# Completion tracking for the staged fp16 query/key parts between ScalarE, VectorE, the SP queue and DRAM

A Trainium2 kernel in raw Bass, reviewed for correctness before it was run.

## The reference

~~~python
import numpy as np
import jax
import jax.numpy as jnp
def _softmax(x, axis=-1):
    return jax.nn.softmax(x, axis=axis)
def _gelu(x):
    return jax.nn.gelu(x, approximate=True)
def _silu(x):
    return jax.nn.silu(x)
def _sigmoid(x):
    return jax.nn.sigmoid(x)
def _layernorm(x, axis=-1, eps=1e-05):
    m = jnp.mean(x, axis=axis, keepdims=True)
    v = jnp.var(x, axis=axis, keepdims=True)
    return (x - m) / jnp.sqrt(v + eps)
def _scatter_add(tgt, idx, src, axis=0):
    return tgt.at[idx].add(src)
def _segment_sum(src, seg, n):
    return jax.ops.segment_sum(src, seg, n)
kernel_name = 'mk_adaln_d2_jaxref_r8_84080a'
def setup_inputs(seed: int=0):
    np.random.seed(seed)
    _w = jnp.asarray
    def _L0_attn_setup():
        import jax, jax.numpy as jnp
        import numpy as np
        D_MODEL = 256
        NUM_HEADS = 16
        HEAD_DIM = D_MODEL // NUM_HEADS
        SCALE = HEAD_DIM ** (-0.5)
        ALPHA = 1.0
        key = jax.random.key(seed)
        ks = jax.random.split(key, 9)
        B, T = (2, 256)
        s = 0.02
        w = lambda k: jax.random.normal(k, (D_MODEL, D_MODEL), jnp.float32) * s
        b = lambda k: jax.random.normal(k, (D_MODEL,), jnp.float32) * s
        return {'x': jax.random.normal(ks[0], (B, T, D_MODEL), jnp.float32), 'q_w': w(ks[1]), 'q_b': b(ks[2]), 'k_w': w(ks[3]), 'k_b': b(ks[4]), 'v_w': w(ks[5]), 'v_b': b(ks[6]), 'o_w': w(ks[7]), 'o_b': b(ks[8])}
    _L0_attn_in = _L0_attn_setup()
    def _L0_ffn_setup():
        import jax, jax.numpy as jnp
        import numpy as np
        HIDDEN = 256
        INTER = 704
        B, S = (2, 256)
        def _ternary(key, shape):
            return jax.random.randint(key, shape, -1, 2).astype(jnp.float32)
        key = jax.random.key(seed)
        ks = jax.random.split(key, 7)
        x = jax.random.normal(ks[0], (B, S, HIDDEN), dtype=jnp.float32)
        gate_w = _ternary(ks[1], (INTER, HIDDEN))
        up_w = _ternary(ks[2], (INTER, HIDDEN))
        down_w = _ternary(ks[3], (HIDDEN, INTER))
        gate_s = jax.random.uniform(ks[4], (INTER,), minval=0.01, maxval=0.1, dtype=jnp.float32)
        up_s = jax.random.uniform(ks[5], (INTER,), minval=0.01, maxval=0.1, dtype=jnp.float32)
        down_s = jax.random.uniform(ks[6], (HIDDEN,), minval=0.01, maxval=0.1, dtype=jnp.float32)
        return {'x': x, 'gate_w': gate_w, 'up_w': up_w, 'down_w': down_w, 'gate_s': gate_s, 'up_s': up_s, 'down_s': down_s}
    _L0_ffn_in = _L0_ffn_setup()
    _L0_c = _w((lambda *s: np.random.randn(*s).astype(np.float32) * 0.05)(1, 256))
    _L0_wmod = _w((lambda *s: np.random.randn(*s).astype(np.float32) * 0.05)(256, 6 * 256) * 256 ** (-0.5))
    def _L1_attn_setup():
        import jax, jax.numpy as jnp
        import numpy as np
        EMBED_DIM = 256
        NUM_HEADS = 16
        HEAD_DIM = EMBED_DIM // NUM_HEADS
        SCALE = EMBED_DIM ** (-0.5)
        key = jax.random.key(seed)
        ks = jax.random.split(key, 9)
        d = EMBED_DIM
        s = 1.0 / np.sqrt(d)
        inp = {'x': jax.random.normal(ks[0], (2, 256, d), dtype=jnp.float32), 'wq': jax.random.uniform(ks[1], (d, d), jnp.float32, -s, s), 'bq': jnp.zeros((d,), jnp.float32), 'wk': jax.random.uniform(ks[2], (d, d), jnp.float32, -s, s), 'bk': jnp.zeros((d,), jnp.float32), 'wv': jax.random.uniform(ks[3], (d, d), jnp.float32, -s, s), 'bv': jnp.zeros((d,), jnp.float32), 'wo': jax.random.uniform(ks[4], (d, d), jnp.float32, -s, s), 'bo': jnp.zeros((d,), jnp.float32)}
        return inp
    _L1_attn_in = _L1_attn_setup()
    def _L1_ffn_setup():
        import jax, jax.numpy as jnp
        import numpy as np
        HIDDEN = 256
        N_EXPERTS = 8
        N_SHARED = 2
        TOP_K = 2
        MOE_FF = 176
        SHARED_FF = N_SHARED * MOE_FF
        SCALE = 2.5
        BATCH, SEQ = (2, 128)
        key = jax.random.key(seed)
        ks = jax.random.split(key, 8)
        s = 0.02
        return {'hidden_states': jax.random.normal(ks[0], (BATCH, SEQ, HIDDEN), jnp.float32), 'gate_w': jax.random.normal(ks[1], (N_EXPERTS, HIDDEN), jnp.float32) * s, 'shared_wg': jax.random.normal(ks[2], (SHARED_FF, HIDDEN), jnp.float32) * s, 'shared_wu': jax.random.normal(ks[3], (SHARED_FF, HIDDEN), jnp.float32) * s, 'shared_wd': jax.random.normal(ks[4], (HIDDEN, SHARED_FF), jnp.float32) * s, 'exp_wg': jax.random.normal(ks[5], (N_EXPERTS, MOE_FF, HIDDEN), jnp.float32) * s, 'exp_wu': jax.random.normal(ks[6], (N_EXPERTS, MOE_FF, HIDDEN), jnp.float32) * s, 'exp_wd': jax.random.normal(ks[7], (N_EXPERTS, HIDDEN, MOE_FF), jnp.float32) * s}
    _L1_ffn_in = _L1_ffn_setup()
    _L1_c = _w((lambda *s: np.random.randn(*s).astype(np.float32) * 0.05)(1, 256))
    _L1_wmod = _w((lambda *s: np.random.randn(*s).astype(np.float32) * 0.05)(256, 6 * 256) * 256 ** (-0.5))
    _d = {'L0_attn_x': _L0_attn_in['x'], 'L0_attn_q_w': _L0_attn_in['q_w'], 'L0_attn_q_b': _L0_attn_in['q_b'], 'L0_attn_k_w': _L0_attn_in['k_w'], 'L0_attn_k_b': _L0_attn_in['k_b'], 'L0_attn_v_w': _L0_attn_in['v_w'], 'L0_attn_v_b': _L0_attn_in['v_b'], 'L0_attn_o_w': _L0_attn_in['o_w'], 'L0_attn_o_b': _L0_attn_in['o_b'], 'L0_ffn_gate_w': _L0_ffn_in['gate_w'], 'L0_ffn_up_w': _L0_ffn_in['up_w'], 'L0_ffn_down_w': _L0_ffn_in['down_w'], 'L0_ffn_gate_s': _L0_ffn_in['gate_s'], 'L0_ffn_up_s': _L0_ffn_in['up_s'], 'L0_ffn_down_s': _L0_ffn_in['down_s'], 'L0_c': _L0_c, 'L0_wmod': _L0_wmod, 'L1_attn_wq': _L1_attn_in['wq'], 'L1_attn_bq': _L1_attn_in['bq'], 'L1_attn_wk': _L1_attn_in['wk'], 'L1_attn_bk': _L1_attn_in['bk'], 'L1_attn_wv': _L1_attn_in['wv'], 'L1_attn_bv': _L1_attn_in['bv'], 'L1_attn_wo': _L1_attn_in['wo'], 'L1_attn_bo': _L1_attn_in['bo'], 'L1_ffn_gate_w': _L1_ffn_in['gate_w'], 'L1_ffn_shared_wg': _L1_ffn_in['shared_wg'], 'L1_ffn_shared_wu': _L1_ffn_in['shared_wu'], 'L1_ffn_shared_wd': _L1_ffn_in['shared_wd'], 'L1_ffn_exp_wg': _L1_ffn_in['exp_wg'], 'L1_ffn_exp_wu': _L1_ffn_in['exp_wu'], 'L1_ffn_exp_wd': _L1_ffn_in['exp_wd'], 'L1_c': _L1_c, 'L1_wmod': _L1_wmod}
    _x0 = _d['L0_attn_x']
    _d['L0_attn_x'] = jax.random.normal(jax.random.fold_in(jax.random.key(seed), 1), (1, 2048, 256), dtype=_x0.dtype)
    del _x0
    return _d
def reference(L0_attn_x, L0_attn_q_w, L0_attn_q_b, L0_attn_k_w, L0_attn_k_b, L0_attn_v_w, L0_attn_v_b, L0_attn_o_w, L0_attn_o_b, L0_ffn_gate_w, L0_ffn_up_w, L0_ffn_down_w, L0_ffn_gate_s, L0_ffn_up_s, L0_ffn_down_s, L0_c, L0_wmod, L1_attn_wq, L1_attn_bq, L1_attn_wk, L1_attn_bk, L1_attn_wv, L1_attn_bv, L1_attn_wo, L1_attn_bo, L1_ffn_gate_w, L1_ffn_shared_wg, L1_ffn_shared_wu, L1_ffn_shared_wd, L1_ffn_exp_wg, L1_ffn_exp_wu, L1_ffn_exp_wd, L1_c, L1_wmod):
    def _L0_attn_ref(x, q_w, q_b, k_w, k_b, v_w, v_b, o_w, o_b):
        import jax, jax.numpy as jnp
        import numpy as np
        D_MODEL = 256
        NUM_HEADS = 16
        HEAD_DIM = D_MODEL // NUM_HEADS
        SCALE = HEAD_DIM ** (-0.5)
        ALPHA = 1.0
        B, T, D = x.shape
        H, HD = (NUM_HEADS, HEAD_DIM)
        def proj_split(w, bias):
            y = x @ w.T + bias
            return y.reshape(B, T, H, HD).transpose(0, 2, 1, 3).reshape(B * H, T, HD)
        Q = proj_split(q_w, q_b)
        K = proj_split(k_w, k_b)
        V = proj_split(v_w, v_b)
        S = jnp.einsum('hid,hjd->hij', K, Q) * SCALE
        idx = jnp.arange(T)
        delta = idx[:, None] - idx[None, :]
        decay = jnp.where(delta < 0, 0.0, -delta.astype(jnp.float32) ** ALPHA)
        S = jnp.where(delta < 0, -jnp.inf, S) + decay
        C = jax.nn.softmax(S, axis=-1)
        attn = jnp.einsum('hij,hjd->hid', C, V)
        attn = attn.reshape(B, H, T, HD).transpose(0, 2, 1, 3).reshape(B, T, D)
        return attn @ o_w.T + o_b
    def _L0_ffn_ref(x, gate_w, up_w, down_w, gate_s, up_s, down_s):
        import jax, jax.numpy as jnp
        import numpy as np
        HIDDEN = 256
        INTER = 704
        B, S = (2, 256)
        def _ternary(key, shape):
            return jax.random.randint(key, shape, -1, 2).astype(jnp.float32)
        b, s, h = x.shape
        xf = x.reshape(b * s, h)
        g = jnp.einsum('th,ih->ti', xf, gate_w) * gate_s
        u = jnp.einsum('th,ih->ti', xf, up_w) * up_s
        hdn = jax.nn.silu(g) * u
        out = jnp.einsum('ti,hi->th', hdn, down_w) * down_s
        return out.reshape(b, s, -1)
    def _L1_attn_ref(x, wq, bq, wk, bk, wv, bv, wo, bo):
        import jax, jax.numpy as jnp
        import numpy as np
        EMBED_DIM = 256
        NUM_HEADS = 16
        HEAD_DIM = EMBED_DIM // NUM_HEADS
        SCALE = EMBED_DIM ** (-0.5)
        b, t, d = x.shape
        h, hd = (NUM_HEADS, HEAD_DIM)
        q = (x @ wq + bq).reshape(b, t, h, hd).transpose(0, 2, 1, 3)
        k = (x @ wk + bk).reshape(b, t, h, hd).transpose(0, 2, 1, 3)
        v = (x @ wv + bv).reshape(b, t, h, hd).transpose(0, 2, 1, 3)
        scores = jnp.einsum('bhqd,bhkd->bhqk', q, k) * SCALE
        probs = jax.nn.softmax(scores, axis=-1)
        attn = jnp.einsum('bhqk,bhkd->bhqd', probs, v)
        attn = attn.transpose(0, 2, 1, 3).reshape(b, t, d)
        return attn @ wo + bo
    def _L1_ffn_ref(hidden_states, gate_w, shared_wg, shared_wu, shared_wd, exp_wg, exp_wu, exp_wd):
        import jax, jax.numpy as jnp
        import numpy as np
        HIDDEN = 256
        N_EXPERTS = 8
        N_SHARED = 2
        TOP_K = 2
        MOE_FF = 176
        SHARED_FF = N_SHARED * MOE_FF
        SCALE = 2.5
        BATCH, SEQ = (2, 128)
        B, S, D = hidden_states.shape
        T = B * S
        xf = hidden_states.reshape(T, D)
        scores = jax.nn.sigmoid(xf @ gate_w.T)
        topk_w, topk_idx = jax.lax.top_k(scores, TOP_K)
        topk_w = topk_w / (topk_w.sum(axis=-1, keepdims=True) + 1e-20)
        topk_w = topk_w * SCALE
        shared_out = jax.nn.silu(xf @ shared_wg.T) * (xf @ shared_wu.T) @ shared_wd.T
        h = jax.nn.silu(jnp.einsum('td,efd->etf', xf, exp_wg)) * jnp.einsum('td,efd->etf', xf, exp_wu)
        all_out = jnp.einsum('etf,edf->etd', h, exp_wd)
        picked = all_out[topk_idx, jnp.arange(T)[:, None]]
        routed_out = (topk_w[..., None] * picked).sum(axis=1)
        return (shared_out + routed_out).reshape(B, S, D)
    x = L0_attn_x
    mod = (_silu(L0_c) @ L0_wmod).reshape(L0_c.shape[0], 6, 1, -1)
    sa, ca, ga, sb, cb, gb = (mod[:, 0], mod[:, 1], mod[:, 2], mod[:, 3], mod[:, 4], mod[:, 5])
    ga = (2 * (ga >= 0) - 1) * jnp.maximum(jnp.abs(ga), 0.25)
    gb = (2 * (gb >= 0) - 1) * jnp.maximum(jnp.abs(gb), 0.25)
    h = _layernorm(x, axis=-1) * (1 + ca) + sa
    x = x + ga * _L0_attn_ref(h, L0_attn_q_w, L0_attn_q_b, L0_attn_k_w, L0_attn_k_b, L0_attn_v_w, L0_attn_v_b, L0_attn_o_w, L0_attn_o_b)
    h = _layernorm(x, axis=-1) * (1 + cb) + sb
    x = x + gb * _L0_ffn_ref(h, L0_ffn_gate_w, L0_ffn_up_w, L0_ffn_down_w, L0_ffn_gate_s, L0_ffn_up_s, L0_ffn_down_s)
    mod = (_silu(L1_c) @ L1_wmod).reshape(L1_c.shape[0], 6, 1, -1)
    sa, ca, ga, sb, cb, gb = (mod[:, 0], mod[:, 1], mod[:, 2], mod[:, 3], mod[:, 4], mod[:, 5])
    ga = (2 * (ga >= 0) - 1) * jnp.maximum(jnp.abs(ga), 0.25)
    gb = (2 * (gb >= 0) - 1) * jnp.maximum(jnp.abs(gb), 0.25)
    h = _layernorm(x, axis=-1) * (1 + ca) + sa
    x = x + ga * _L1_attn_ref(h, L1_attn_wq, L1_attn_bq, L1_attn_wk, L1_attn_bk, L1_attn_wv, L1_attn_bv, L1_attn_wo, L1_attn_bo)
    h = _layernorm(x, axis=-1) * (1 + cb) + sb
    x = x + gb * _L1_ffn_ref(h, L1_ffn_gate_w, L1_ffn_shared_wg, L1_ffn_shared_wu, L1_ffn_shared_wd, L1_ffn_exp_wg, L1_ffn_exp_wu, L1_ffn_exp_wd)
    return x
_drawn_inputs = setup_inputs
def setup_inputs(seed=0):
    import zlib
    import numpy as np
    out = dict(_drawn_inputs(seed))
    spreads = {'L1_attn_bq': (0.0, 0.8),
     'L1_attn_bk': (0.0, 0.8),
     'L1_attn_bv': (0.0, 0.504),
     'L1_attn_bo': (0.0, 0.334)}
    factors = {'L0_attn_q_w': 8.0,
     'L0_attn_q_b': 8.0,
     'L0_attn_k_w': 8.0,
     'L0_attn_k_b': 8.0,
     'L0_attn_v_w': 3.22,
     'L0_attn_v_b': 8.0,
     'L0_attn_o_w': 3.212,
     'L0_attn_o_b': 8.0,
     'L1_attn_wq': 8.0,
     'L1_attn_wk': 8.0,
     'L1_attn_wv': 8.0,
     'L1_attn_wo': 3.795,
     'L1_ffn_gate_w': 8.0,
     'L1_ffn_shared_wg': 8.0,
     'L1_ffn_shared_wu': 8.0,
     'L1_ffn_shared_wd': 8.0,
     'L1_ffn_exp_wg': 8.0,
     'L1_ffn_exp_wu': 8.0,
     'L1_ffn_exp_wd': 8.0}
    for name, (base, spread) in spreads.items():
        noise = np.random.default_rng([zlib.crc32(name.encode()), seed]).standard_normal(out[name].shape)
        drawn = base * np.exp(spread * noise) if base else spread * noise
        out[name] = jnp.asarray(drawn.astype(out[name].dtype))
    for name, factor in factors.items():
        out[name] = (out[name] * factor).astype(out[name].dtype)
    return out
~~~

## The kernel before

This version failed with a semaphore race:

~~~text
SemaphoreRace: Activation (I-14382) waits for semaphore $130 parts_stored >= 32, which can be met by SP (I-84) (incremented it to 16), SP (I-85) (incremented it to 32) and also by SP (I-87) (incremented it to 48), SP (I-88) (incremented it to 64): on hardware the wait may pass after either.
~~~

Parts that the change does not touch are left out, as marked.

~~~python
from contextlib import ExitStack
import numpy as np
import concourse.bass as bass
from concourse import mybir
F32 = mybir.dt.float32
F16 = mybir.dt.float16
BF16 = mybir.dt.bfloat16
ALU = mybir.AluOpType
ACT = mybir.ActivationFunctionType
AX = mybir.AxisListType
P = 128
T = 2048
D = 256
KD = D // P
NT = T // P
CH = 512
NCH = T // CH
TPC = CH // P
H = 16
HD = D // H
HG = 4
NG = H // HG
HP = HG // 2
NU = NCH * NG
GF = HG * HD
VW = HD + 1
ROW_PARTS = (0, 0, 1)
COL_PARTS = (0, 1, 0)
C0 = 2
M0 = C0 + HD * len(ROW_PARTS)
KM = M0
KS = M0 + 2
BIG = 2048.0
SCALES = (HD ** -0.5, D ** -0.5)
EPS = 1e-5
NE = 8
FE = 176
F0 = 704
F1 = NE * FE + 2 * FE
FS = (F0, F1)
NC = tuple(-(-f // P) for f in FS)
RC = NE * FE // P
NLAY = 2
CAUSAL = (True, False)
ROUTE = ((0, 3 * NT // 4), (3 * NT // 4, NT))
# ... lines 46 to 112 left out
def ffn0_walk():
# ... lines 114 to 120 left out
    def next_rows(tc):
        return [("qk", 1, tc, 0), ("qk", 1, tc, 1), ("keys", 1, tc)]
    for c in range(NC[0]):
        out.extend([("hid", 0, 0, c), tail(0, c)])
# ... lines 125 to 174 left out
def prologue_walk():
    out = [("cv",), ("st", 0, 0), ("nm", 0, 0), ("st", 0, 1), ("mod", 0), ("ln", 0, 0), ("nm", 0, 1), ("st", 0, 2)]
    out += [("qk", 0, 0, 0), ("qk", 0, 0, 1), ("keys", 0, 0), ("ln", 0, 1), ("gates", 0), ("wo", 0), ("v", 0, 0), ("nm", 0, 2)]
    out += [("st", 0, 3), ("rows", 0, 0), ("rows", 0, 1), ("rows", 0, 2), ("rows", 0, 3)]
    out += [("qk", 0, 1, 0), ("qk", 0, 1, 1), ("keys", 0, 1), ("ln", 0, 2), ("v", 0, 1), ("nm", 0, 3)]
    out += [("mod", 1), ("xb", 0, 0), ("xb", 0, 1), ("xb", 0, 2), ("xb", 0, 3)]
    out += [("qk", 0, 2, 0), ("qk", 0, 2, 1), ("keys", 0, 2), ("ln", 0, 3), ("v", 0, 2), ("gates", 1)]
    out += [("qk", 0, 3, 0), ("qk", 0, 3, 1), ("keys", 0, 3), ("v", 0, 3)]
    return out
def whole_walk():
# ... lines 185 to 187 left out
IN_SLOT = ("mod", "ln", "qk", "v", "max", "mt", "ft", "bt", "op", "hid", "dn", "we", "lg", "rw")
def adaln_two_layers(nc, a):
    ctx = ExitStack()
    with ctx:
        def sb(name, shape, dt=F32):
            return ctx.enter_context(nc.sbuf_tensor(name, shape, dt))
        def sem(name):
            return ctx.enter_context(nc.semaphore(name))
        KW = H // 2 * T // 2
# ... lines 197 to 204 left out
        w_row = sb("w_row", [P, KD, D])
        w_col = sb("w_col", [P, KD, D])
        w_v = sb("w_v", [P, KD, D])
        w_o = sb("w_o", [P, KD, D])
        b_row = sb("b_row", [P, KD])
        b_col = sb("b_col", [P, KD])
        b_v = sb("b_v", [P, D])
        b_o = sb("b_o", [P, D])
        out_sb = sb("out_sb", [P, CH])
        rden = sb("rden", [P, TPC, HG])
        mrow_t = sb("mrow_t", [P, CH], F16)
        mpart = sb("mpart", [P, NG, TPC * HG, NCH])
        mx = sb("mx", [P, TPC * HG])
        mp = sb("mp", [P, TPC * HG, 32], F16)
        ident = sb("ident", [P, P])
        identh = sb("identh", [P, P], F16)
        identb = sb("identb", [P, P], BF16)
        eye2 = sb("eye2", [P, 2, P], BF16)
        neg_m = sb("neg_m", [P, 2, P], BF16)
        neg_e = sb("neg_e", [P, 2, P], BF16)
        gab = sb("gab", [P, NLAY, 2 * D])
        modc = sb("modc", [P, NLAY, 8])
        stats = sb("stats", [P, TPC, 6])
        mv = sb("mv", [P, 2, TPC, 2])
        rstd = sb("rstd", [P, 2, TPC])
        vare = sb("vare", [P, TPC])
        half = sb("half", [P, TPC])
        c_sb = sb("c_sb", [P, 2 * KD])
        ce = sb("ce", [P, 2 * KD])
        cs = sb("cs", [P, 2 * KD])
        gate_s = sb("gate_s", [P, NC[0]])
        up_s = sb("up_s", [P, NC[0]])
        down_s = sb("down_s", [P, D])
        gate_w = sb("gate_w", [P, KD, NE])
        tri = sb("tri", [P, NE, NE])
        esel = sb("esel", [3 * NE, RC, P], BF16)
        keys = key_region[:, 0:KW].bitcast(F16).rearrange("p (h t) -> p h t", h=H // 2)
        v_sb = v_region[:, :].rearrange("p (t h c) -> p t h c", t=NT, h=H)
        rows = row_region[:, 0:NG * HP * CH // 2].bitcast(F16).rearrange("p (g h t) -> p g h t", g=NG, h=HP)
        attn_n = attn_region[:, 0:TPC * D].rearrange("p (t d) -> p t d", t=TPC)
        attn_t = attn_region[:, TPC * D:].rearrange("p (k t) -> p k t", k=KD)
        xh = attn_region[:, :].rearrange("p (b t d) -> p b t d", b=2, t=TPC)
        WM = KD * 6 * D
        wmod = [key_region[:, KW + y * WM:KW + (y + 1) * WM].rearrange("p (k n) -> p k n", k=KD) for y in range(NLAY)]
        stage0 = KW + 2 * NC[0] * CH
        SW = KD * CH
        stage = [key_region[:, stage0 + b * SW:stage0 + (b + 1) * SW].bitcast(F16).rearrange("p (f k t) -> p f k t", f=KD, k=2)
                 for b in range(2)]
        hid = [[key_region[:, o + b * n * CH:o + (b + 1) * n * CH].rearrange("p (c t) -> p c t", c=n) for b in range(2)]
               for o, n in zip((KW, 0), NC)]
        prob_words = probs[:, :, :, :].rearrange("p b h t -> p (b h t)")
        csb = prob_words[:, 0:2 * KD * P].rearrange("p (k n) -> p k n", k=2 * KD)
        gtmp = prob_words[:, 2 * KD * P:2 * KD * P + 4 * D].rearrange("p (k n) -> p k n", k=2)
        sil = [probs[:, 0, b, :] for b in range(2)]
        utmp = [probs[:, 0, 2 + b, :] for b in range(2)]
        wx = [probs[:, 1, 2 * b:2 * b + 2, :] for b in range(2)]
        down = [row_region[:, NG * HP * CH // 2:NG * HP * CH // 2 + NC[0] * D].rearrange("p (c d) -> p c d", c=NC[0]),
                v_region[:, 0:NC[1] * D].rearrange("p (c d) -> p c d", c=NC[1])]
        up_gate = [[ffn_w[:, i, 0:KD * FS[y]].rearrange("p (k f) -> p k f", k=KD) for i in range(2)]
                   for y in range(NLAY)]
        ro = [0]
        def take(n):
            ro[0] += n
            return row_region[:, ro[0] - n:ro[0]]
        r_s = take(NT * NE).rearrange("p (t e) -> p t e", t=NT)
        r_gt = take(NT * NE * NE).rearrange("p (t e f) -> p t e f", t=NT, e=NE)
        r_eq = take(NT * NE * NE).rearrange("p (t e f) -> p t e f", t=NT, e=NE)
        r_rank = take(NT * NE).rearrange("p (t e) -> p t e", t=NT)
        r_w = take(NT * NE).rearrange("p (t e) -> p t e", t=NT)
        r_sum = take(NT)
        r_inv = take(NT)
        r_lo = take(NT * NE).rearrange("p (t e) -> p t e", t=NT)
        r_p = take(NT * 3 * NE // 2).bitcast(BF16).rearrange("p (t k e) -> p t k e", t=NT, k=3)
        wT = take(T // 2).bitcast(BF16)
        psum = ctx.enter_context(nc.psum_tensor("psum", [P, 8, CH], F32))
        parts = nc.dram_tensor("parts", (2, 2, D, T), F16, kind="Internal").ap()
        s_x = [sem(f"x_loaded{tc}") for tc in range(NCH)]
        s_c = sem("c_loaded")
        s_ident = sem("identity_loaded")
        s_const = sem("constants_loaded")
        s_kc = sem("key_constants_loaded")
        s_wmod = [sem(f"modulation_weights_loaded{y}") for y in range(NLAY)]
        s_wattn = sem("attention_weights_loaded")
        s_wffn = sem("ffn_weights_loaded")
        s_wdown = sem("down_weights_loaded")
        s_dve = sem("vector_chain")
        s_pool = sem("gpsimd_chain")
        s_ce = sem("exp_c_done")
        s_cs = sem("silu_c_spread")
        s_modc = sem("shifts_and_scales_ready")
        s_mod = sem("gates_ready")
        s_wo = sem("output_weights_scaled")
        s_wd = sem("down_weights_scaled")
        s_xb = sem("output_bias_added")
        s_mv = sem("ln_stats_ready")
        s_rstd = sem("ln_rstd_ready")
        s_xh = sem("normed_ready")
        s_fill = [sem(f"slot_filled{b}") for b in range(2)]
        s_free = [sem(f"slot_drained{b}") for b in range(2)]
        s_h = sem("high_part_ready")
        s_part = sem("parts_stored")
        s_key = [sem(f"keys_loaded{q}") for q in range(NCH)]
        s_row = [sem(f"rows_loaded{g}") for g in range(NG)]
        s_mp = sem("max_parts_ready")
        s_mrow = sem("max_rows_placed")
        s_e = sem("scores_ready")
        s_p = sem("probs_ready")
        s_pv = sem("probs_used")
        s_oc = sem("attn_copied")
        s_g = sem("gate_product")
        s_sil = sem("silu_ready")
        s_ut = sem("routed_product_ready")
        s_rp = sem("router_parts_ready")
        s_out = sem("output_stored")
        walk = whole_walk()
        slot, nth, seen = {}, {}, {}
        for item in walk:
            if item[0] in IN_SLOT:
                slot[item] = len(slot)
            seen[item[0]] = seen.get(item[0], 0) + 1
            nth[item] = seen[item[0]]
        def filled(*item):
            return s_fill[slot[item] % 2], slot[item] // 2 + 1
        def drained(*item):
            return s_free[slot[item] % 2], slot[item] // 2 + 1
        def bank_of(item):
            return 3 + 2 * (slot[item] % 2)
        def bank(b):
            return psum[:, b, :]
        def both(b):
            return psum[:, b:b + 2, :].rearrange("p a n -> p (a n)")
        def rows_loaded(y, n):
            i = n // NG
            return 128 * (i + 1) if y == 0 else 128 * NCH + 128 + 96 * i
        def xh_buf(q, tc):
            return 1 if q % 2 else tc % 2
        def last_hid(tc):
            return [it for it in walk if it[0] == "hid" and it[1] == 0 and it[2] == tc][-1]
        block = ctx.enter_context(nc.Block())
        @block.sync
        def _(sp):
            def load_attn(y):
                for dst, name in ((w_row, "w_row"), (w_col, "w_col"), (w_v, "w_v")):
                    sp.dma_start(dst[:, :, :], a[f"{name}{y}"].rearrange("(k p) n -> p k n", p=P)).then_inc(s_wattn, 16)
                sp.dma_start(w_o[:, :, :], a[f"w_o{y}"].rearrange("(k p) n -> p k n", p=P)).then_inc(s_wattn, 16)
                sp.dma_start(b_row[:, :], a[f"b_row{y}"]).then_inc(s_wattn, 16)
                sp.dma_start(b_col[:, :], a[f"b_col{y}"]).then_inc(s_wattn, 16)
                sp.dma_start(b_v[:, :], a[f"b_v{y}"].partition_broadcast(P)).then_inc(s_wattn, 16)
                sp.dma_start(b_o[:, :], a[f"b_o{y}"].partition_broadcast(P)).then_inc(s_wattn, 16)
            def load_ffn(y):
                for i, name in enumerate(("w_gate", "w_up")):
                    sp.dma_start(up_gate[y][i], a[f"{name}{y}"].rearrange("(k p) n -> p k n", p=P)).then_inc(s_wffn, 16)
            def load_down(y):
                full = FS[y] // P
                sp.dma_start(down[y][:, 0:full, :], a[f"w_down{y}"][0:full * P, :].rearrange("(c p) d -> p c d", p=P)).then_inc(s_wdown, 16)
                sp.dma_start(down[y][0:FS[y] - full * P, full, :], a[f"w_down{y}"][full * P:FS[y], :]).then_inc(s_wdown, 16)
            def store_parts(y, tc, side):
                k = nth["qk", y, tc, side]
                sp.wait_ge(*drained("qk", y, tc, side))
                for f in range(KD):
                    sp.dma_start(parts[side, :, f * P:(f + 1) * P, tc * CH:(tc + 1) * CH].rearrange("k f t -> f k t"),
                                 stage[(k - 1) % 2][:, f, :, :]).then_inc(s_part, 16)
            def load_rows(y, n):
                i, g = n // NG, n % NG
                if n >= NG:
                    sp.wait_ge(s_e, HG * (S0[y] + first_step(y, n - NG + 1)))
                for par in range(2):
                    if y == 0 or i == 0:
                        sp.dma_start(rows[64 * par:64 * par + C0, g, :, :],
                                     a[f"row_const{y}"][:, :, i * CH:(i + 1) * CH]).then_inc(s_row[g], 16)
                    for k, part in enumerate(ROW_PARTS):
                        src = parts[0, part, g * GF:(g + 1) * GF, i * CH:(i + 1) * CH].rearrange(
                            "(h r c) t -> r c h t", r=2, c=HD)[par]
                        lo = 64 * par + C0 + HD * k
                        sp.dma_start(rows[lo:lo + HD, g, :, :], src).then_inc(s_row[g], 16)
            def load_keys(y, q):
                sp.wait_ge(s_part, 32 * nth["qk", y, q, 1])
                if y and q == 0:
                    sp.wait_ge(s_e, HG * S0[1])
                tok = slice(q * CH, (q + 1) * CH)
                for par in range(2):
                    for k, part in enumerate(COL_PARTS):
                        src = parts[1, part, :, tok].rearrange("(h r c) t -> r c h t", r=2, c=HD)[par]
                        lo = 64 * par + C0 + HD * k
                        sp.dma_start(keys[lo:lo + HD, :, tok], src).then_inc(s_key[q], 16)
            def place_maximum(y, n):
                sp.wait_ge(*drained("mt", y, n))
                for h in range(HG):
                    lo = 64 * (h % 2) + M0
                    sp.dma_start(rows[lo:lo + 2, n % NG, h // 2, :], mrow_t[32 * h:32 * h + 2, :]).then_inc(s_mrow, 16)
            def load_x(tc):
                sp.dma_start(x_sb[:, tc * TPC:(tc + 1) * TPC, :],
                             a["x"][tc * CH:(tc + 1) * CH, :].rearrange("(t p) d -> p t d", p=P)).then_inc(s_x[tc], 16)
            def load_wmod(y):
                sp.dma_start(wmod[y], a[f"wmod{y}"].rearrange("(k p) n -> p k n", p=P)).then_inc(s_wmod[y], 16)
            sp.dma_start(c_sb[:, :], a["c"]).then_inc(s_c, 16)
            load_x(0)
            sp.dma_start(ident[:, :], a["ident"]).then_inc(s_ident, 16)
            load_wmod(0)
            load_x(1)
            load_attn(0)
            load_x(2)
            load_x(3)
            for par in range(2):
                sp.dma_start(keys[64 * par:64 * par + C0, :, :], a["col_far"]).then_inc(s_kc, 16)
                sp.dma_start(keys[64 * par + M0:64 * par + KS, :, :], a["col_max"]).then_inc(s_kc, 16)
            load_wmod(1)
            for dst, name in ((identh, "identh"), (identb, "identb"), (gate_s, "gate_s"), (up_s, "up_s")):
                sp.dma_start(dst[:, :], a[name]).then_inc(s_const, 16)
            for dst, name in ((eye2, "eye2"), (neg_m, "neg_m"), (neg_e, "neg_e"), (esel, "esel")):
                sp.dma_start(dst[:, :, :], a[name]).then_inc(s_const, 16)
            sp.dma_start(down_s[:, :], a["down_s"].partition_broadcast(P)).then_inc(s_const, 16)
            sp.dma_start(gate_w[:, :, :], a["gate_w"].rearrange("(k p) n -> p k n", p=P)).then_inc(s_const, 16)
            sp.dma_start(tri[:, :, :], a["tri"].partition_broadcast(P)).then_inc(s_const, 16)
            for it in walk:
                if it[0] == "qk":
                    store_parts(*it[1:])
                elif it[0] == "keys":
                    load_keys(*it[1:])
                    if it[1:] == (0, NCH - 1):
                        load_ffn(0)
                        load_down(0)
                elif it[0] == "rows":
                    load_rows(*it[1:])
                elif it[0] == "place":
                    place_maximum(*it[1:])
                elif it == ("load", 1):
                    sp.wait_ge(*filled("op", 0, NCH - 1))
                    load_attn(1)
                elif it == ("load", 2):
                    sp.wait_ge(s_pv, S0[2])
                    load_down(1)
                elif it[0] == "mp" and it[1:] == (1, 2):
                    sp.wait_ge(s_mp, nth[it])
                    load_ffn(1)
                elif it[0] == "dn" and it[1] == 1:
                    sp.wait_ge(*drained(*it))
                    for t in range(TPC * it[2], TPC * it[2] + TPC):
                        sp.dma_start(a["out"][t * P:(t + 1) * P, :], x_sb[:, t, :]).then_inc(s_out, 16)
            sp.wait_ge(s_out, 16 * NT)
        @block.gpsimd
        def _(pool):
            chain = [0]
            def link(ins):
                chain[0] += 1
                ins.then_inc(s_pool, 1)
                pool.wait_ge(s_pool, chain[0])
            def reciprocal_root(q, tc):
                j = nth["st", q, tc] - 1
                pool.wait_ge(s_mv, j + 1)
                if j:
                    pool.wait_ge(s_rstd, j)
                link(nc.gpsimd.tensor_scalar(vare[:, :], mv[:, j % 2, :, 1], EPS, None, ALU.add))
                if j >= 2:
                    pool.wait_ge(s_xh, j - 1)
                nc.gpsimd.tensor_tensor(rstd[:, j % 2, :], vare[:, :], half[:, :], ALU.pow).then_inc(s_rstd, 1)
            def scale_wo(y):
                pool.wait_ge(s_mod, y + 1)
                pool.wait_ge(s_wattn, 128 * (y + 1))
                for g in range(KD):
                    link(nc.gpsimd.tensor_tensor(w_o[:, g, :], w_o[:, g, :], gab[:, y, 0:D], ALU.mult))
                nc.gpsimd.tensor_tensor(b_o[:, :], b_o[:, :], gab[:, y, 0:D], ALU.mult).then_inc(s_wo, 1)
                pool.wait_ge(s_wo, y + 1)
            def add_bias(y, tc):
                pool.wait_ge(s_xh, nth["nm", 2 * y, tc])
                for t in range(TPC * tc, TPC * tc + TPC):
                    ins = nc.gpsimd.tensor_tensor(x_sb[:, t, :], x_sb[:, t, :], b_o[:, :], ALU.add)
                ins.then_inc(s_xb, 1)
            def scale_down(y):
                pool.wait_ge(s_wdown, 32 * (y + 1))
                if y == 0:
                    pool.wait_ge(s_const, 16 * 11)
                    link(nc.gpsimd.tensor_tensor(gab[:, y, D:2 * D], gab[:, y, D:2 * D], down_s[:, :], ALU.mult))
                for c in range(NC[y]):
                    f = fsize(y, c)
                    ins = nc.gpsimd.tensor_tensor(down[y][0:f, c, :], down[y][0:f, c, :], gab[0:f, y, D:2 * D], ALU.mult)
                ins.then_inc(s_wd, 1)
# ... lines 482 to 492 left out
        def _(pe):
# ... lines 494 to 513 left out
            def ln(item):
                q, tc = item[1:]
                b = open_slot(item)
                pe.wait_ge(s_xh, nth["nm", q, tc])
                for c in range(KD):
                    for t in range(TPC):
# ... lines 520 to 562 left out
            def max_transpose(item):
                b = open_slot(item)
                pe.wait_ge(s_mp, nth["mp", item[1], item[2]])
                for r in range(TPC):
                    mm = pe.matmul(bank(b)[:, r * P:(r + 1) * P], mp[:, r * HG:(r + 1) * HG, :].rearrange("p h c -> p (h c)"),
# ... lines 568 to 604 left out
            def sums_transpose(item):
                b = open_slot(item)
                pe.wait_ge(s_oc, nth["oc", item[1], item[2]])
                for t in range(TPC):
                    mm = pe.transpose(bank(b)[:, t * P:(t + 1) * P], out_sb[:, t * P:(t + 1) * P], ident[:, :])
# ... lines 610 to 639 left out
                for d in range(KD):
                    mm = pe.matmul(psum[0:f, b + 1, :], up_gate[y][1][:, d, c * P:c * P + f], hT[:, d, tok],
                                   start=(d == 0), stop=(d == KD - 1))
                mm.then_inc(filled(*item)[0], 1)
            def spread_weights(item):
                tc, c2 = item[1:]
                b = open_slot(item)
                pe.wait_ge(*drained("rw", tc))
                for c in range(2 * c2, min(2 * c2 + 2, RC)):
                    mm = pe.matmul(bank(b + c % 2), esel[:, c, :], wT[0:3 * NE, tc * CH:(tc + 1) * CH], start=True, stop=True)
                mm.then_inc(filled(*item)[0], 1)
            def down_product(item):
                y, tc = item[1:]
                b = open_slot(item)
                pe.wait_ge(s_wd, y + 1)
                for it in [it for it in walk if it[0:3] == ("hid", y, tc)][-2:]:
                    pe.wait_ge(*drained(*it))
                for r in range(TPC):
                    for c in range(NC[y]):
                        f = fsize(y, c)
                        mm = pe.matmul(both(b)[:, r * D:(r + 1) * D], hid[y][tc % 2][0:f, c, r * P:(r + 1) * P],
                                       down[y][0:f, c, :], start=(c == 0), stop=(c == NC[y] - 1))
                mm.then_inc(filled(*item)[0], 1)
            def logits(item):
                lo, hi = ROUTE[item[1]]
                b = open_slot(item)
                pe.wait_ge(*drained("ln", 3, hi // TPC - 1))
                for t in range(lo, hi):
                    for k in range(KD):
                        mm = pe.matmul(bank(b)[:, t * NE:(t + 1) * NE], hT[:, k, t * P:(t + 1) * P], gate_w[:, k, :],
                                       start=(k == 0), stop=(k == KD - 1))
                mm.then_inc(filled(*item)[0], 1)
            def router_transpose(item):
                tc = item[1]
                b = open_slot(item)
                pe.wait_ge(s_rp, 2 if tc == NCH - 1 else 1)
                for r in range(TPC):
                    mm = pe.matmul(psum[0:3 * NE, b, r * P:(r + 1) * P],
                                   r_p[:, tc * TPC + r, :, :].rearrange("p k e -> p (k e)"), identb[:, :], start=True, stop=True)
                mm.then_inc(filled(*item)[0], 1)
            pe.wait_ge(s_ident, 16)
            for it in walk:
                if it[0] == "mod":
                    modulation(it)
                elif it[0] == "ln":
                    ln(it)
                elif it[0] == "qk":
                    project(it)
                elif it[0] == "v":
                    value(it)
                elif it[0] == "max":
                    if it[1:3] == (0, 0) and it[3:] == (0, 0, 0):
                        pe.wait_ge(s_const, 16 * 11)
                    max_pair(it)
                elif it[0] == "mt":
                    max_transpose(it)
                elif it[0] == "sc":
                    scores(*it[1:])
                elif it[0] == "pv":
                    values(*it[1:])
                elif it[0] == "ft":
                    sums_transpose(it)
                elif it[0] == "bt":
                    back_transpose(it)
                elif it[0] == "op":
                    output(it)
                elif it[0] == "hid":
                    hidden(it)
                elif it[0] == "we":
                    spread_weights(it)
                elif it[0] == "dn":
                    down_product(it)
                elif it[0] == "lg":
                    logits(it)
                elif it[0] == "rw":
                    router_transpose(it)
        @block.scalar
        def _(act):
            act.wait_ge(s_c, 16)
            nc.scalar.activation(ce[:, :], c_sb[:, :], ACT.Exp, scale=-1.0).then_inc(s_ce, 1)
            def ln(item):
                q, tc = item[1:]
                y = q // 2
                b = bank_of(item)
                act.wait_ge(s_modc, y + 1)
                if q % 2:
                    act.wait_ge(*filled("v", y, tc))
                elif q == 2:
                    act.wait_ge(*filled(*last_hid(tc)))
                act.wait_ge(*filled(*item))
                for c in range(KD):
                    i = 4 * (q % 2) + c
                    ins = nc.scalar.activation(hT[:, c, tc * CH:(tc + 1) * CH], bank(b + c), ACT.Identity,
                                               bias=modc[:, y, i:i + 1], scale=modc[:, y, i + 2:i + 3])
                ins.then_inc(drained(*item)[0], 1)
            def high_parts(item):
                y, tc, side = item[1:]
                k = nth[item]
                act.wait_ge(*filled(*item))
                if k > 2:
                    act.wait_ge(s_part, 32 * (k - 2))
                for f in range(KD):
                    nc.scalar.activation(stage[(k - 1) % 2][:, f, 0, :], bank(bank_of(item) + f), ACT.Identity,
                                         bias=(b_row, b_col)[side][:, f:f + 1]).then_inc(s_h, 1)
            def exps(y, s, n, jt, hp):
                i = n // NG
                off = max(0, jt - TPC * i) * P if CAUSAL[y] else 0
                if s == 0 and y == 0 and hp == 0:
                    act.wait_ge(s_mod, NLAY)
                if S0[y] + s >= 2 and hp == 0:
                    act.wait_ge(s_pv, S0[y] + s - 1)
                for par in range(2):
                    e = HG * (S0[y] + s) + 2 * hp + par
                    act.wait_ge(s_e, e + 1)
                    nc.scalar.activation(probs[:, (S0[y] + s) % 2, 2 * hp + par, off:CH], psum[:, e % 3, off:CH],
                                         ACT.Exp, scale=SCALES[y]).then_inc(s_p, 1)
            def copy_maximum(item):
                act.wait_ge(*filled(*item))
                if nth[item] > 1:
                    act.wait_ge(s_mrow, 64 * (nth[item] - 1))
                nc.scalar.activation(mrow_t[:, :], bank(bank_of(item)), ACT.Identity).then_inc(drained(*item)[0], 1)
            def copy_out(item):
                y, n = item[1:]
                act.wait_ge(s_pv, S0[y] + first_step(y, n + 1))
                if nth[item] > 1:
                    u = nth[item] - 2
                    act.wait_ge(*filled("ft", u // NU, u % NU))
                nc.scalar.activation(out_sb[:, :], bank(7), ACT.Identity).then_inc(s_oc, 1)
            def copy_features(item):
                y, i = item[1:]
                act.wait_ge(*filled(*item))
                if i:
                    act.wait_ge(*filled("ln", 2 * y + 1, i - 1))
                elif y:
                    act.wait_ge(*filled("ln", 2, NCH - 1))
                else:
                    act.wait_ge(*filled("ln", 0, NCH - 1))
                nc.scalar.activation(attn_t[:, :, :].rearrange("p k t -> p (k t)"), both(bank_of(item)), ACT.Identity).then_inc(
                    drained(*item)[0], 1)
            def silu(item):
                y, tc, c = item[1:]
                k, f = nth[item], fsize(y, c)
                act.wait_ge(s_g, k)
                if k > 2:
                    before = [it for it in walk if it[0] == "hid"][k - 3]
                    if before[1] == 1 and before[3] < RC:
                        act.wait_ge(s_ut, [it for it in walk if it[0] == "hid" and it[1] == 1 and it[3] < RC].index(before) + 1)
                    else:
                        act.wait_ge(*drained(*before))
                nc.scalar.activation(sil[k % 2][0:f, :], psum[0:f, bank_of(item), :], ACT.Silu,
                                     scale=gate_s[0:f, c:c + 1] if y == 0 else 1.0).then_inc(s_sil, 1)
            def copy_weights(item):
                k = nth[item]
                act.wait_ge(*filled(*item))
                if k > 2:
                    tc, c2 = [it for it in walk if it[0] == "we"][k - 3][1:]
                    act.wait_ge(*drained("hid", 1, tc, min(2 * c2 + 1, RC - 1)))
                n = min(2, RC - 2 * item[2])
                nc.scalar.activation(wx[k % 2][:, 0:n, :], psum[:, bank_of(item):bank_of(item) + n, :], ACT.Identity).then_inc(
                    drained(*item)[0], 1)
            def router_exp(item):
                lo, hi = ROUTE[item[1]]
                act.wait_ge(*filled(*item))
                nc.scalar.activation(r_s[:, lo:hi, :], bank(bank_of(item))[:, lo * NE:hi * NE].rearrange("p (t e) -> p t e", e=NE),
                                     ACT.Exp, scale=-1.0).then_inc(drained(*item)[0], 1)
            for it in walk:
                if it[0] == "ln":
                    ln(it)
                elif it[0] == "qk":
                    high_parts(it)
                elif it[0] == "sc":
                    exps(*it[1:])
                elif it[0] == "mt":
                    copy_maximum(it)
                elif it[0] == "oc":
                    copy_out(it)
                elif it[0] == "bt":
                    copy_features(it)
                elif it[0] == "hid":
                    silu(it)
                elif it[0] == "we":
                    copy_weights(it)
                elif it[0] == "lg":
                    router_exp(it)
        @block.vector
        def _(dve):
            chain = [0]
            def link(ins):
                chain[0] += 1
                ins.then_inc(s_dve, 1)
                dve.wait_ge(s_dve, chain[0])
            V = nc.vector
            def silu_of_c():
                link(V.memset(mp[:, :, :], 0.0))
                link(V.memset(v_sb[:, :, :, HD], 1.0))
                dve.wait_ge(s_ce, 1)
                link(V.tensor_scalar(ce[:, :], ce[:, :], 1.0, None, ALU.add))
                link(V.reciprocal(ce[:, :], ce[:, :]))
                link(V.tensor_tensor(cs[:, :], ce[:, :], c_sb[:, :], ALU.mult))
                for k in range(2 * KD):
                    ins = V.tensor_copy(csb[:, k, :], cs[:, k:k + 1].to_broadcast([P, P]))
# ... lines 841 to 856 left out
            def stats_of(q, tc):
                j = nth["st", q, tc] - 1
                if q == 0:
                    dve.wait_ge(s_x[tc], 16)
# ... lines 861 to 874 left out
            def normed(q, tc):
                j = nth["nm", q, tc] - 1
                dve.wait_ge(s_rstd, j + 1)
                if q % 2:
# ... lines 879 to 887 left out
            def low_parts(item):
                y, tc, side = item[1:]
                k = nth[item]
                for f in range(KD):
                    dve.wait_ge(s_h, KD * (k - 1) + f + 1)
                    ins = V.scalar_tensor_tensor(stage[(k - 1) % 2][:, f, 1, :], bank(bank_of(item) + f),
                                                 (b_row, b_col)[side][:, f:f + 1], stage[(k - 1) % 2][:, f, 0, :],
                                                 ALU.add, ALU.subtract)
                ins.then_inc(drained(*item)[0], 1)
# ... lines 897 to 917 left out
            def add_to_x(item):
                y, i = item[1:]
                if item[0] == "op":
                    dve.wait_ge(s_xb, nth["xb", y, i])
                dve.wait_ge(*filled(*item))
                tiles = x_sb[:, TPC * i:TPC * i + TPC, :].rearrange("p t d -> p (t d)")
# ... lines 924 to 944 left out
            def hidden(item):
                y, tc, c = item[1:]
                k, f, b = nth[item], fsize(y, c), bank_of(item)
                dve.wait_ge(s_sil, k)
                dve.wait_ge(*filled(*item))
# ... lines 950 to 955 left out
                elif c < RC:
# ... lines 957 to 959 left out
                    dve.wait_ge(*drained("we", tc, c // 2))
                    V.tensor_tensor(dst, utmp[k % 2], wx[nth["we", tc, c // 2] % 2][:, c % 2, :], ALU.mult).then_inc(
                        drained(*item)[0], 1)
                else:
# ... lines 964 to 994 left out
            for it in walk:
# ... lines 996 to 1003 left out
                elif it[0] == "nm":
                    normed(*it[1:])
                elif it[0] == "qk":
                    low_parts(it)
                elif it[0] == "v":
# ... lines 1009 to 1072 left out
def kernel(**inputs):
# ... lines 1074 to 1077 left out
    aps = {k: nc.dram_tensor(f"in_{k}", x.shape, mybir.dt.from_np(x.dtype), kind="ExternalInput").ap()
           for k, x in arrays.items()}
    aps["out"] = nc.dram_tensor("out", (T, D), F32, kind="ExternalOutput").ap()
# ... lines 1081 to 1084 left out
~~~

## The change

Projected query and key features are split into fp16 high and low parts in two alternating SBUF stage buffers, stored to a DRAM scratch tensor, and reloaded in the layout that the score matmuls need. The change gives each stage buffer its own store-completion semaphore. ScalarE then waits only for the stores of the buffer it is about to overwrite, and the key loader waits on both semaphores before it reads the scratch tensor back. This removes the ambiguity in which the stores of one buffer could satisfy a wait meant for the other.

~~~diff
--- before.py
+++ after.py
@@ -301,9 +301,9 @@
         s_xh = sem("normed_ready")
         s_fill = [sem(f"slot_filled{b}") for b in range(2)]
         s_free = [sem(f"slot_drained{b}") for b in range(2)]
         s_h = sem("high_part_ready")
-        s_part = sem("parts_stored")
+        s_part = [sem(f"parts_stored{b}") for b in range(2)]
         s_key = [sem(f"keys_loaded{q}") for q in range(NCH)]
         s_row = [sem(f"rows_loaded{g}") for g in range(NG)]
         s_mp = sem("max_parts_ready")
         s_mrow = sem("max_rows_placed")
@@ -362,9 +362,9 @@
                 k = nth["qk", y, tc, side]
                 sp.wait_ge(*drained("qk", y, tc, side))
                 for f in range(KD):
                     sp.dma_start(parts[side, :, f * P:(f + 1) * P, tc * CH:(tc + 1) * CH].rearrange("k f t -> f k t"),
-                                 stage[(k - 1) % 2][:, f, :, :]).then_inc(s_part, 16)
+                                 stage[(k - 1) % 2][:, f, :, :]).then_inc(s_part[(k - 1) % 2], 16)
             def load_rows(y, n):
                 i, g = n // NG, n % NG
                 if n >= NG:
                     sp.wait_ge(s_e, HG * (S0[y] + first_step(y, n - NG + 1)))
@@ -377,9 +377,10 @@
                             "(h r c) t -> r c h t", r=2, c=HD)[par]
                         lo = 64 * par + C0 + HD * k
                         sp.dma_start(rows[lo:lo + HD, g, :, :], src).then_inc(s_row[g], 16)
             def load_keys(y, q):
-                sp.wait_ge(s_part, 32 * nth["qk", y, q, 1])
+                for b in range(2):
+                    sp.wait_ge(s_part[b], 16 * nth["qk", y, q, 1])
                 if y and q == 0:
                     sp.wait_ge(s_e, HG * S0[1])
                 tok = slice(q * CH, (q + 1) * CH)
                 for par in range(2):
@@ -736,9 +737,9 @@
                 y, tc, side = item[1:]
                 k = nth[item]
                 act.wait_ge(*filled(*item))
                 if k > 2:
-                    act.wait_ge(s_part, 32 * (k - 2))
+                    act.wait_ge(s_part[(k - 1) % 2], 32 * ((k - 1) // 2))
                 for f in range(KD):
                     nc.scalar.activation(stage[(k - 1) % 2][:, f, 0, :], bank(bank_of(item) + f), ACT.Identity,
                                          bias=(b_row, b_col)[side][:, f:f + 1]).then_inc(s_h, 1)
             def exps(y, s, n, jt, hp):
~~~

## The check

The check is the build for the chip, then a run in the instruction-level simulator with its race detector on. The run must end, and the outputs must be finite and agree with the reference within bounds. The ways it can end:

A. it passes
B. a data race: two accesses to the same memory (SBUF, PSUM or DRAM) that nothing orders, a PSUM bank conflict among them
C. a semaphore race: a wait that different increments can meet, or an increment or clear that is not ordered with a wait and can change what the wait sees
D. deadlock or hang: instructions wait on each other for ever, whether the build finds the cycle, the simulator stops, or the run times out
E. NaN or inf turns up in an output or on the way
F. wrong values: finite, but they differ from the reference by more than the check allows
G. a read of memory that was never written or still holds another tile's data, or an access out of bounds
H. the build refuses the kernel: no space, an operand or instruction that the hardware rules do not allow, or a check of the builder such as low-precision accumulation
I. the chip stops the program with an error

## The review, before the run

**The reported race.** The old ScalarE wait for k=3 asked for 32 on one semaphore. The four DMAs of stores 1 and 2 could all be in flight on that semaphore together. The Trainium skill's DMA page ("DMA: Bandwidth & Descriptors") says that two DMAs in flight on one semaphore can fill each other's count, and it advises one semaphore per in-flight slot. The change follows that advice.

**Counts, ScalarE side.** Store k issues `KD` = 2 DMAs, so it adds 32 to `s_part[(k - 1) % 2]`. The wait is `32 * ((k - 1) // 2)`.
- k=3 waits for 32 on semaphore 0, which is store 1.
- k=4 waits for 32 on semaphore 1, which is store 2.
- k=5 waits for 64 on semaphore 0, which is stores 1 and 3.
- k=16 waits for 224 on semaphore 1, which is the seven stores 2 to 14.

Each threshold is the full total of all earlier stores from that buffer.

**Can a later store meet the wait?** Store k itself would be the next increment on that semaphore. SP issues it after `sp.wait_ge(*drained("qk", y, tc, side))`. VectorE signals that drain after `dve.wait_ge(s_h, KD * (k - 1) + f + 1)`, and ScalarE increments `s_h` only after passing its `s_part` wait. Store k is therefore ordered behind the wait, and the wait has one possible set of increments.

**Counts, key loader.** `16 * nth["qk", y, q, 1]` equals 32 per store only if that index is even. The prologue and `next_rows` both emit side 0, side 1, then `keys`, so the indices are 2, 4, 6, 8 and then 10, 12, 14, 16. For index 10 each semaphore must reach 160, which is five stores. SP issues no store of the next pair before this wait in its own program, so no extra increments are in flight.

**DRAM readback.** `load_keys` reads side 1 and `load_rows` reads side 0. `load_rows` has no `s_part` wait of its own and relies on SP having passed `load_keys` for that chunk. That holds for the visible `rows` items, and waiting on both semaphores keeps it true. Layer 1 stores reuse `parts` only after PE has consumed the layer 0 rows and keys.

**Stage reuse.** The high part is written after the buffer's stores complete. The low part follows through `s_h`. The wait is weaker than before, since it no longer covers the other buffer, but the other buffer is not touched.

**Deadlock.** Item k needs store k-2, which SP issues earlier in the same walk. No new cycle appears.

**Layout and space.** Each stage is 1024 fp32 words, or 2×2×512 fp16. `stage0` is `KW + 6144`, where the two `wmod` areas and `hid[0]` end and `hid[1]` also ends. One more semaphore is harmless: `parts_stored` was number 130 and about twenty follow it.

**PSUM.** ScalarE on bank b+1 can overlap VectorE on bank b, but these are different banks. VectorE reads each bank only after ScalarE's `s_h` increment for that bank.

**Other DMA semaphores.**
- `s_x` and `s_wmod` are split per use, and `s_key` is split per chunk.
- `s_const` is waited at its full 11 transfers, and `s_wattn` at 128 per layer.
- `s_row` totals 128 or 96 per trip, matching `rows_loaded`. Its reloads wait for `s_e`, or for layer 1's first trip follow the `s_e` wait in `load_keys(1, 0)`.
- `s_mrow` batches are separated by ScalarE's wait for `64 * (nth[item] - 1)`.
- `load_attn(1)` overwrites `b_o` after `op(0, 3)`. GpSimd's last layer 0 bias add precedes that through `ln(1, 2)` and `copy_features`.

**Numerics.** The change alters no arithmetic.

**Least trust.** The earlier failure concerned the first reuse of a stage buffer, so the rest of the program may not have been examined under the race detector. The aliased regions (`probs`, `attn_region`, `row_region`) and the omitted PE waits on `s_row`, `s_mrow` and `s_kc` are the likeliest sources of another fault. A leftover scalar use of `s_part` in omitted code would break the build, but every expected user is visible and converted.

Chances: A 0.64, B 0.10, C 0.11, D 0.03, E 0.01, F 0.06, G 0.03, H 0.01, I 0.01.

Forecast: A.

## The result

The version read memory that it had not written, or went out of bounds.

~~~text
RuntimeError: Attempt to read data for psum tensor psum (id: 1) accessed memory that's partially uninitialized
~~~

## The repair

A later version passed the same check. Against the failing version:

~~~diff
--- before.py
+++ after.py
@@ -827,18 +827,19 @@
             chain = [0]
             def link(ins):
                 chain[0] += 1
                 ins.then_inc(s_dve, 1)
                 dve.wait_ge(s_dve, chain[0])
             V = nc.vector
             def silu_of_c():
                 link(V.memset(mp[:, :, :], 0.0))
                 link(V.memset(v_sb[:, :, :, HD], 1.0))
+                link(V.memset(bank(7), 0.0))
                 dve.wait_ge(s_ce, 1)
                 link(V.tensor_scalar(ce[:, :], ce[:, :], 1.0, None, ALU.add))
                 link(V.reciprocal(ce[:, :], ce[:, :]))
                 link(V.tensor_tensor(cs[:, :], ce[:, :], c_sb[:, :], ALU.mult))
                 for k in range(2 * KD):
                     ins = V.tensor_copy(csb[:, k, :], cs[:, k:k + 1].to_broadcast([P, P]))
                 ins.then_inc(s_cs, 1)
             def shifts(item):
                 y, b = item[1], bank_of(item)
~~~

## Why

**The fault.** ScalarE's `copy_out` evacuates the attention accumulator with `nc.scalar.activation(out_sb[:, :], bank(7), ACT.Identity).then_inc(s_oc, 1)`. `bank(7)` is `psum[:, 7, :]`, which is all 128 partitions by 512 columns.

The matmuls that fill bank 7 do not produce 128 rows. `HD` is 256 // 16 = 16, and `VW = HD + 1` is 17: sixteen value features plus one column of ones, set by `link(V.memset(v_sb[:, :, :, HD], 1.0))`, for the softmax sum. A group holds `HG = 4` heads, so one group writes at most 4 × 17 = 68 partitions, and at least 60 are never written. The body of `values` is left out. Heads starting at partitions 0, 32, 64 and 96 would leave the last 15 of each 32 empty, and the count does not depend on that placement.

Nothing visible fills those rows. `bank_of` returns 3 or 5, so slot work uses banks 3 to 6, and scores use `psum[:, e % 3, off:CH]`, which is banks 0 to 2.

**Order of events.** `copy_out` waits on `s_pv` for the group's products, so its order is right. It then reads a bank in which some rows hold results and the rest were never written. The simulator calls that "partially uninitialized" on `psum tensor psum`.

**Relation to the change.** The `s_part` split does not touch bank 7. The same `copy_out` line stands in the earlier version, which the race detector stopped at a wait on `parts_stored`. With that race gone, the run reached the next fault.

**The repair.** The one added line is `link(V.memset(bank(7), 0.0))`, in VectorE's setup. Every row of the bank is then defined before any attention product. Later products overwrite their own rows, and the padding stays zero. The Trainium skill's PSUM page says that VectorE writes leave the accumulate bits alone and that a matmul leaves data on inactive partitions untouched. One clear therefore lasts for all groups and both layers. `link` makes VectorE wait for the memset before `s_cs` is signalled.

This is a cure and not a mask, because the copied padding now has a known, finite value. The repair changes nothing else, and the version with it passed.

**Not settled.** The message names neither the instruction nor the bank. That it was `copy_out` is inferred from the repair and the row count, and the row count takes `VW` as the width of each head's product, which the omitted body of `values` would have to confirm. The wait that keeps PE behind the memset is in omitted code.

## On a chip

By the Trainium skill's PSUM page, such a read returns data: the unwritten rows give 0.0 in the first kernel of a fresh process and otherwise whatever an earlier kernel left there. Finite leftovers would ride in the padding of `out_sb` into `sums_transpose`, whose consumer is left out. A leftover NaN or inf could spread if the identity product multiplies it by zero, but nothing shown settles whether harm would follow.

## The review in hindsight

The review traced the semaphore change correctly but forecast A and gave G only 0.03. Its PSUM paragraph checked the order of VectorE's reads behind `s_h` and said "ScalarE on bank b+1 can overlap VectorE on bank b, but these are different banks." Both points concern the projection slots. Bank 7 is never mentioned, and no PSUM read was compared with the region that its matmuls write. Full coverage was not checked.

The printed lines suggested the comparison. `copy_out` reads all of `bank(7)`, while `VW = HD + 1` and `HG = 4` point to at most 68 written rows.

Two contrasts pointed the same way. `max_transpose` also feeds a whole-bank copy, but its padded operand is cleared by `link(V.memset(mp[:, :, :], 0.0))`. Some visible reads of partly filled banks are narrowed, as in `psum[0:f, bank_of(item), :]`. Bank 7 had neither a clear nor a narrowed read.

"Least trust" rightly warned that code past the earlier failure may not have been examined. It then pointed to aliased SBUF regions and semaphore waits, not to first reads. The body of `values` was left out, so the exact rows could not be confirmed, but the doubt could have been raised.

## What to carry to other kernels

For each evacuation of a PSUM bank, compare the rows and columns read with those that the matmuls write. Heads or groups padded out to 32-partition strips leave gaps that a whole-bank copy will read. Either narrow the read or clear the bank once, with a wait that puts the clear ahead of the bank's first matmul. On trn2 a VectorE memset persists on partitions that no later matmul or engine write names. When a change removes the fault that stopped the last run, review the code beyond that point as if it had never been run.
